# A change to a kernel

A Trainium2 kernel in Tile. Each change is traced through the code before it is run; then its result is given, and at the end why.

## The inputs

From the reference program:

~~~python
kernel_name = 'mk_macaron_d1_jaxref_r8_867f2d'
_drawn_inputs = setup_inputs
def setup_inputs(seed: int=0):
    np.random.seed(seed)
    _w = jnp.asarray
    def _L0_attn_setup():
        import jax, jax.numpy as jnp
        import numpy as np
        B, L, D = (2, 256, 128)
        H, HD = (16, 64)
        LD = 32
        key = jax.random.key(seed)
        ks = jax.random.split(key, 6)
        s = lambda fan_in: 1.0 / np.sqrt(fan_in)
        x_bld = jax.random.normal(ks[0], (B, L, D), dtype=jnp.float32)
        Wq = jax.random.normal(ks[1], (D, H, HD), dtype=jnp.float32) * s(D)
        Wkv_down = jax.random.normal(ks[2], (D, LD), dtype=jnp.float32) * s(D)
        Wk_up = jax.random.normal(ks[3], (LD, H, HD), dtype=jnp.float32) * s(LD)
        Wv_up = jax.random.normal(ks[4], (LD, H, HD), dtype=jnp.float32) * s(LD)
        Wout = jax.random.normal(ks[5], (H, HD, D), dtype=jnp.float32) * s(H * HD)
        return {'x_bld': x_bld, 'Wq': Wq, 'Wkv_down': Wkv_down, 'Wk_up': Wk_up, 'Wv_up': Wv_up, 'Wout': Wout}
    _L0_attn_in = _L0_attn_setup()
    def _L0_ffn_setup():
        import jax, jax.numpy as jnp
        import numpy as np
        INT4_QMAX = 7.0
        def simulate_quantize_int4(w):
            scale = jnp.max(jnp.abs(w)) / INT4_QMAX
            q = jnp.clip(jnp.round(w / scale), -8.0, 7.0)
            return q * scale
        key = jax.random.key(seed)
        k_x, k_w, k_bias, k_a, k_b = jax.random.split(key, 5)
        d_in, features, rank = (128, 128, 16)
        x = jax.random.normal(k_x, (4, 1024, d_in), dtype=jnp.float32)
        kernel = jax.random.normal(k_w, (d_in, features), dtype=jnp.float32)
        bias = jax.random.normal(k_bias, (features,), dtype=jnp.float32)
        a = jax.random.normal(k_a, (d_in, rank), dtype=jnp.float32) * (1.0 / np.sqrt(d_in))
        b = jax.random.normal(k_b, (rank, features), dtype=jnp.float32) * 0.01
        return {'x': x, 'kernel': kernel, 'bias': bias, 'a': a, 'b': b}
    _L0_ffn_in = _L0_ffn_setup()
    _d = {'L0_attn_x_bld': _L0_attn_in['x_bld'], 'L0_attn_Wq': _L0_attn_in['Wq'], 'L0_attn_Wkv_down': _L0_attn_in['Wkv_down'], 'L0_attn_Wk_up': _L0_attn_in['Wk_up'], 'L0_attn_Wv_up': _L0_attn_in['Wv_up'], 'L0_attn_Wout': _L0_attn_in['Wout'], 'L0_ffn_kernel': _L0_ffn_in['kernel'], 'L0_ffn_bias': _L0_ffn_in['bias'], 'L0_ffn_a': _L0_ffn_in['a'], 'L0_ffn_b': _L0_ffn_in['b']}
    _x0 = _d['L0_attn_x_bld']
    _d['L0_attn_x_bld'] = jax.random.normal(jax.random.fold_in(jax.random.key(seed), 1), (16, 512, 128), dtype=_x0.dtype)
    del _x0
    return _d
def setup_inputs(seed=0):
    import zlib
    import numpy as np
    out = dict(_drawn_inputs(seed))
    spreads = {}
    factors = {'L0_ffn_a': 8.0, 'L0_ffn_b': 8.0}
    for name, (base, spread) in spreads.items():
        noise = np.random.default_rng([zlib.crc32(name.encode()), seed]).standard_normal(out[name].shape)
        drawn = base * np.exp(spread * noise) if base else spread * noise
        out[name] = jnp.asarray(drawn.astype(out[name].dtype))
    for name, factor in factors.items():
        out[name] = (out[name] * factor).astype(out[name].dtype)
    return out
~~~

## The kernel

This version passes the check below. Parts that the changes do not touch are left out, as marked.

~~~python
from contextlib import ExitStack
import concourse.bass as bass
import concourse.tile as tile
from concourse import bass_isa, mybir
from concourse.bass import ts
from concourse.masks import make_causal_mask, make_identity
from concourse._compat import with_exitstack
F32 = mybir.dt.float32
BF16 = mybir.dt.bfloat16
AF = mybir.ActivationFunctionType
ALU = mybir.AluOpType
AX = mybir.AxisListType
PSUM = bass.MemoryType.PSUM
P = 128
EPS = 1e-5
MASK = -1e30
ROUND = 12582912.0
@with_exitstack
def macaron_kernel(
    ctx: ExitStack,
# ... lines 21 to 24 left out
    wk_t: bass.AP,
    wv_t: bass.AP,
    wout: bass.AP,
    ffn_w: bass.AP,
    ffn_bias: bass.AP,
    ffn_a_t: bass.AP,
    ffn_b: bass.AP,
    out: bass.AP,
):
    nc = tc.nc
    B, L, D = x.shape
    LD = wkv.shape[1]
    R = ffn_b.shape[0]
    HD = 64
    H = wq_t.shape[0] // HD
    NT = L // P
    NW = H * HD // P
    HG = P // LD
    NG = H // HG
    assert D == P and NT * P == L and L <= 512 and HG == 4 and H % HG == 0
    scale = HD**-0.5
    assert scale == 0.125
    const = ctx.enter_context(tc.tile_pool(name="const", bufs=1))
# ... lines 48 to 54 stand in the diff
    ps_o = ctx.enter_context(tc.tile_pool(name="ps_o", bufs=1, space=PSUM))
    ps_m = ctx.enter_context(tc.tile_pool(name="ps_m", bufs=1, space=PSUM))
    ctx.enter_context(tc.manual_schedule())
    nc.scalar.preload_act_table_set("natural_log_exp_and_others")
    def load_x(b):
        x_sb = io.tile([P, NT, D], F32, tag="x", name=f"x_{b}")
        nc.sync.dma_start(x_sb, x[b].rearrange("(t p) d -> p t d", p=P))
        return x_sb
    xs = {0: load_x(0)}
    w_sb = const.tile([P, D], F32, tag="w_sb", name="w_sb")
    nc.scalar.dma_start(w_sb, ffn_w)
    a_sb = const.tile([R, D], F32, tag="a_sb", name="a_sb")
    nc.scalar.dma_start(a_sb, ffn_a_t)
    b_sb = const.tile([R, D], F32, tag="b_sb", name="b_sb")
    nc.scalar.dma_start(b_sb, ffn_b)
    bias_sb = const.tile([P, D], F32, tag="bias_sb", name="bias_sb")
    nc.scalar.dma_start(bias_sb, ffn_bias.partition_broadcast(P))
    wkv_sb = const.tile([P, LD], F32, tag="wkv_sb", name="wkv_sb")
    nc.scalar.dma_start(wkv_sb, wkv)
    def load_heads(src, n, name):
        t = const.tile([P, NW, n], F32, tag=name, name=name)
        nc.sync.dma_start(t, src.rearrange("(t p) n -> p t n", p=P))
        return t
    wq_sb = load_heads(wq_t, D, "wq_sb")
    wk_sb = load_heads(wk_t, LD, "wk_sb")
    xs[1] = load_x(1)
    wv_sb = load_heads(wv_t, LD, "wv_sb")
    wo_sb = load_heads(wout, D, "wo_sb")
    ident = const.tile([P, P], F32, tag="ident", name="ident")
    make_identity(nc, ident)
    ones_b = const.tile([P, P], BF16, tag="ones_b", name="ones_b")
    nc.vector.memset(ones_b, 1.0)
    ones_f = const.tile([P, P], F32, tag="ones_f", name="ones_f")
    nc.vector.memset(ones_f, 1.0)
    terms = []
    for k in range(2):
        t3 = const.tile([P, NT, P], BF16, tag=f"terms{k}", name=f"terms{k}")
        nc.vector.memset(t3, 0.0)
        terms.append(t3)
    ident_b = const.tile([P, P], BF16, tag="ident_b", name="ident_b")
    nc.vector.tensor_copy(ident_b, ident)
    eye_b = const.tile([P, LD], BF16, tag="eye_b", name="eye_b")
    for h in range(HG):
        rows = slice(h * LD, (h + 1) * LD)
        nc.vector.tensor_copy(eye_b[rows, :], ident[rows, ts(h, LD)])
    eye2_b = const.tile([P, 2, LD], BF16, tag="eye2_b", name="eye2_b")
    for k in range(2):
        nc.vector.tensor_copy(eye2_b[:, k, :], eye_b)
    mask_w = const.tile([P, NT, P], BF16, tag="mask_w", name="mask_w")
    nc.gpsimd.memset(mask_w, 0.0)
    def masks():
        for h in range(HG):
            rows = slice(h * LD, (h + 1) * LD)
            nc.gpsimd.affine_select(
                mask_w[rows, :, :], mask_w[rows, :, :], pattern=[[-LD, NT], [1, P]],
                compare_op=ALU.is_ge, fill=MASK, base=0, channel_multiplier=-1,
            )
    idle = ps_o.tile([P, 512], F32, tag="o", name="idle")
    def keep_clock(n):
        for _ in range(n):
            nc.tensor.matmul(idle[:, :P], lhsT=ident, rhs=ident, start=True, stop=True)
    def split(v, n, name):
        c = const.tile([P, n], F32, tag=f"{name}_c", name=f"{name}_c")
        hi = const.tile([P, n], F32, tag=f"{name}_hi", name=f"{name}_hi")
        lo = const.tile([P, n], F32, tag=f"{name}_lo", name=f"{name}_lo")
        nc.vector.tensor_scalar(c, v, 4097.0, None, ALU.mult)
        nc.vector.tensor_tensor(hi, c, v, ALU.subtract)
        nc.vector.tensor_tensor(hi, c, hi, ALU.subtract)
        nc.vector.tensor_tensor(lo, v, hi, ALU.subtract)
        return hi, lo
    def divisor(den, name):
        rden = const.tile([P, 1], F32, tag=f"{name}_r", name=f"{name}_r")
        nc.vector.reciprocal(rden, den)
        nden = const.tile([P, 1], F32, tag=f"{name}_n", name=f"{name}_n")
        nc.vector.tensor_scalar(nden, den, -1.0, None, ALU.mult)
        return (rden, *split(nden, 1, f"{name}_sd"))
    def divide(num, den, n, name):
        rden, d_hi, d_lo = den
        q = const.tile([P, n], F32, tag=f"{name}_q", name=f"{name}_q")
        nc.vector.tensor_scalar(q, num, rden, None, ALU.mult)
        q_hi, q_lo = split(q, n, f"{name}_sq")
        rest = const.tile([P, n], F32, tag=f"{name}_e", name=f"{name}_e")
        nc.vector.scalar_tensor_tensor(rest, q_hi, d_hi, num, ALU.mult, ALU.add)
        nc.vector.scalar_tensor_tensor(rest, q_hi, d_lo, rest, ALU.mult, ALU.add)
        nc.vector.scalar_tensor_tensor(rest, q_lo, d_hi, rest, ALU.mult, ALU.add)
        nc.vector.scalar_tensor_tensor(rest, q_lo, d_lo, rest, ALU.mult, ALU.add)
        nc.vector.scalar_tensor_tensor(q, rest, rden, q, ALU.mult, ALU.add)
# ... lines 142 to 145 left out
    w_eff = const.tile([P, D], F32, tag="w_eff", name="w_eff")
    def largest_weight():
        wmax = const.tile([P, 1], F32, tag="wmax", name="wmax")
        nc.vector.tensor_reduce(wmax, w_sb, AX.X, ALU.max, apply_absolute_value=True)
        tp = ps_m.tile([P, 512], F32, tag="m", name="wmax_t")
        nc.tensor.transpose(tp[:1, :P], wmax, ident)
        top = const.tile([1, 1], F32, tag="wtop", name="wtop")
        nc.vector.tensor_reduce(top, tp[:1, :P], AX.X, ALU.max)
        row = const.tile([1, P], F32, tag="wrow", name="wrow")
        nc.vector.tensor_scalar(row, ones_f[:1, :], top, None, ALU.mult)
        tp = ps_m.tile([P, 512], F32, tag="m", name="wrow_t")
        nc.tensor.transpose(tp[:, :1], row, ident[:1, :1])
        wmax_all = const.tile([P, 1], F32, tag="wmax_all", name="wmax_all")
        nc.vector.tensor_copy(wmax_all, tp[:, :1])
        return wmax_all
    def quantised(qscale, ab):
        quant = divide(w_sb, divisor(qscale, "qw"), D, "qw")
        nc.vector.tensor_scalar(quant, quant, ROUND, -ROUND, ALU.add, ALU.add)
        nc.vector.tensor_scalar(quant, quant, 7.0, -8.0, ALU.min, ALU.max)
        nc.vector.tensor_scalar(quant, quant, qscale, None, ALU.mult)
        nc.vector.tensor_tensor(w_eff, ab[:, :D], quant, ALU.add)
        nc.vector.tensor_scalar(w_eff, w_eff, 0.5, None, ALU.mult)
    wqk = const.tile([P, NW, 2, LD], F32, tag="wqk", name="wqk")
    wqk_flat = wqk.rearrange("p t r c -> p (t r c)")
    wqk_ps = ps_s.tile([P, 2, 512], F32, tag="sx", name="wqk_ps")
    def query_weights():
        for t in range(NW):
            for r in range(2):
                rows = slice(r * HD, (r + 1) * HD)
                nc.tensor.matmul(
                    wqk_ps[:, r, ts(t, LD)], lhsT=wq_sb[rows, t, :], rhs=wk_sb[rows, t, :],
                    start=True, stop=True,
                )
    def query_weights_out():
        for r in range(2):
            nc.vector.tensor_scalar(
                wqk[:, :, r, :],
                wqk_ps[:, r, : NW * LD].rearrange("p (t c) -> p t c", c=LD),
                scale, None, ALU.mult,
            )
    wvo = const.tile([P, NG, D], F32, tag="wvo", name="wvo")
    def value_weights():
        for r in range(2):
            rows = slice(r * HD, (r + 1) * HD)
            acc = ps_m.tile([P, 512], F32, tag="m", name=f"wvo_ps{r}")
            for g in range(NG):
                for j in range(r, HG, 2):
                    nc.tensor.matmul(
                        acc[ts(j, LD), ts(g, D)], lhsT=wv_sb[rows, (g * HG + j) // 2, :],
                        rhs=wo_sb[rows, (g * HG + j) // 2, :], start=True, stop=True,
                    )
            for j in range(r, HG, 2):
                nc.vector.tensor_copy(
                    wvo[ts(j, LD), :, :], acc[ts(j, LD), : NG * D].rearrange("p (g d) -> p g d", d=D)
                )
            yield
    wkv4 = const.tile([P, HG, LD], F32, tag="wkv4", name="wkv4")
    wkv4_flat = wkv4.rearrange("p j c -> p (j c)")
    def latent_weights():
        for j in range(HG):
            nc.vector.tensor_copy(wkv4[:, j, :], wkv_sb)
    bias_bc = bias_sb.unsqueeze(1).to_broadcast([P, NT, D])
    def ln_stats(src, name, st, blocks):
        if "stats" not in st:
            st["stats"] = small.tile([P, NT, nc.vector.BN_STATS_DIM], F32, tag="stats", name=f"st_{name}")
            st["mv"] = small.tile([P, NT, 2], F32, tag="mv", name=f"mv_{name}")
        for t in blocks:
            nc.vector.bn_stats(st["stats"][:, t, :], src[:, t, :])
        for t in blocks:
            nc.vector.bn_aggr(st["mv"][:, t, :], st["stats"][:, t, :])
        if blocks[-1] == NT - 1:
            st["v"] = small.tile([P, NT], F32, tag="v", name=f"v_{name}")
            nc.vector.tensor_scalar(st["v"], st["mv"][:, :, 1], EPS, 1.0, ALU.add, ALU.mult)
    def ln_rstd(name, st):
        y = st["y"] = small.tile([P, NT], F32, tag="y", name=f"y_{name}")
        nc.scalar.activation(y, st["v"], AF.Ln)
        nc.scalar.activation(y, y, AF.Exp, scale=-0.5)
    def ln_apply(src, name, st):
        v, y = st["v"], st["y"]
        e = small.tile([P, NT], F32, tag="e", name=f"e_{name}")
        nc.vector.tensor_tensor(e, y, y, ALU.mult)
        nc.vector.tensor_tensor(e, e, v, ALU.mult)
        nc.vector.tensor_scalar(e, e, -0.5, 1.5, ALU.mult, ALU.add)
        nc.vector.tensor_tensor(y, y, e, ALU.mult)
        xn = st["xn"] = act2.tile([P, NT, D], F32, tag="xn", name=f"xn_{name}")
        for t in range(NT):
            nc.vector.tensor_scalar(
                xn[:, t, :], src[:, t, :], st["mv"][:, t, 0:1], st["y"][:, t : t + 1],
                ALU.subtract, ALU.mult,
            )
    def ln_turn(name, st, tag):
        tp = ps_m.tile([P, 512], F32, tag="m", name=f"tp_{name}")
        for t in range(NT):
            nc.tensor.transpose(tp[:, ts(t, P)], st["xn"][:, t, :], ident)
        xnt = st["t"] = act2.tile([P, L], F32, tag=tag, name=f"{tag}_{name}")
        nc.scalar.copy(xnt, tp[:, :L])
    def with_bias(src, name, engine):
# ... lines 243 to 252 stand in the diff
    def front(b, st):
        x_sb = xs.pop(b)
        if b + 2 < B:
            xs[b + 2] = load_x(b + 2)
        na, nb = f"a{b}", f"b{b}"
        a, c = {}, {}
        ln_stats(x_sb, na, a, (0, 1))
# ... lines 260 to 273 stand in the diff
        yield
        ln_stats(x1, nb, c, (2, 3))
        yield
        ln_rstd(nb, c)
        yield
        ln_apply(x1, nb, c)
        yield
        ln_turn(nb, c, "xnt_b")
# ... lines 282 to 482 stand in the diff
        return st["ot"]
    def reciprocals(st, g):
        rec = small.tile([P, HG * L // P], F32, tag="rec", name=f"rec_{st['b']}_{g}")
        nc.vector.reciprocal(rec, st["sums", g])
        recs = dram.tile([HG, L], F32, tag="recs", name=f"recs_{st['b']}_{g}")
        nc.sync.dma_start(recs.rearrange("h n -> (h n)").rearrange("(p n) -> p n", p=P), rec)
        rb = st["rb", g] = act2.tile([P, L], F32, tag="rb", name=f"rb_{st['b']}_{g}", bufs=3)
# ... lines 490 to 502 stand in the diff
                    yp[:, t, :], lhsT=st["ot"][:, g, ts(t, P)], rhs=wvo[:, g, :],
                    start=(g == 0 and t == 0), stop=(g == NG - 1), skip_group_check=True,
                )
        for g in range(NG - 1):
            project(g)
            yield
        project(NG - 1)
        x2 = io.tile([P, NT, D], F32, tag="x2", name=f"x2_{b}")
        stats = small.tile([P, NT, nc.vector.BN_STATS_DIM], F32, tag="stats", name=f"st_c{b}")
        mv = small.tile([P, NT, 2], F32, tag="mv", name=f"mv_c{b}")
        nc.vector.tensor_tensor(x2, yp, st["x1"], ALU.add)
        for t in range(NT):
            nc.vector.bn_stats(stats[:, t, :], x2[:, t, :])
        for t in range(NT):
            nc.vector.bn_aggr(mv[:, t, :], stats[:, t, :])
        v, y, e = (small.tile([P, NT], F32, tag=k, name=f"{k}_c{b}") for k in "vye")
        nc.vector.tensor_scalar(v, mv[:, :, 1], EPS, 1.0, ALU.add, ALU.mult)
        nc.scalar.activation(y, v, AF.Ln)
        nc.scalar.activation(y, y, AF.Exp, scale=-0.5)
        nc.vector.tensor_tensor(e, y, y, ALU.mult)
        nc.vector.tensor_tensor(e, e, v, ALU.mult)
        nc.vector.tensor_scalar(e, e, -0.5, 1.5, ALU.mult, ALU.add)
        nc.vector.tensor_tensor(y, y, e, ALU.mult)
        xn = act2.tile([P, NT, D], F32, tag="xn", name=f"xn_c{b}")
        xnt = act2.tile([P, NT, P], F32, tag="xnt_c", name=f"xnt_c_c{b}")
        tps = ps_s.tile([P, 2, 512], F32, tag="sx", name=f"tp_c{b}")
        fp = ps_o.tile([P, NT, D], F32, tag="o", name=f"fp_c{b}")
        x3 = io.tile([P, NT, D], F32, tag="x3", name=f"x3_c{b}")
        for t in range(NT):
            nc.vector.tensor_scalar(xn[:, t, :], x2[:, t, :], mv[:, t, 0:1], y[:, t : t + 1], ALU.subtract, ALU.mult)
        nc.vector.tensor_tensor(x2, x2, bias_bc, ALU.add)
        for t in range(NT):
            nc.tensor.transpose(tps[:, t // 2, ts(t % 2, P)], xn[:, t, :], ident)
        for u in range(2):
            nc.scalar.copy(xnt[:, ts(u, 2), :], tps[:, u, : 2 * P].rearrange("p (t n) -> p t n", n=P))
        for t in range(NT):
            nc.tensor.matmul(fp[:, t, :], lhsT=xnt[:, t, :], rhs=w_eff, start=True, stop=True)
        for u in range(2):
            nc.vector.tensor_tensor(x3[:, ts(u, 2), :], fp[:, ts(u, 2), :], x2[:, ts(u, 2), :], ALU.add)
            queue = nc.scalar if u else nc.sync
# ... lines 543 to 552 stand in the diff
    next(first)
    next(first)
    next(first)
    wmax_all = largest_weight()
    qscale = divide(wmax_all, seven, 1, "qs")
    query_weights()
    nc.vector.tensor_scalar(bias_sb, bias_sb, 0.5, None, ALU.mult)
    next(first)
    next(first)
    ab = ps_m.tile([P, 512], F32, tag="m", name="ab")
    nc.tensor.matmul(ab[:, :D], lhsT=a_sb, rhs=b_sb, start=True, stop=True)
    quantised(qscale, ab)
    keep_clock(14)
    next(first)
    next(first)
    next(first)
    next(first)
    next(first)
    query_weights_out()
    latent_weights()
    keep_clock(16)
    next(first)
    next(first)
    next(first)
# ... lines 577 to 584 stand in the diff
            todo.setdefault(base + x, []).append(gen)
    plan(first, 0, FIRST_STEPS)
    for b in range(1, B):
# ... lines 588 to 623 stand in the diff
    L0_attn_x_bld, L0_attn_Wq, L0_attn_Wkv_down, L0_attn_Wk_up, L0_attn_Wv_up, L0_attn_Wout,
    L0_ffn_kernel, L0_ffn_bias, L0_ffn_a, L0_ffn_b,
):
    import numpy as np
    import concourse.bacc as bacc
    from concourse.bass_utils import run_bass_kernel_spmd
    def heads_first(w):
        w = np.asarray(w)
        return w.reshape(w.shape[0], -1).T
    wout = np.asarray(L0_attn_Wout)
    bias = np.asarray(L0_ffn_bias)
    ins = {
        "x": L0_attn_x_bld,
        "wq_t": heads_first(L0_attn_Wq),
        "wkv": L0_attn_Wkv_down,
        "wk_t": heads_first(L0_attn_Wk_up),
        "wv_t": heads_first(L0_attn_Wv_up),
        "wout": wout.reshape(-1, wout.shape[2]),
        "ffn_w": L0_ffn_kernel,
        "ffn_bias": bias.reshape(1, -1),
        "ffn_a_t": np.asarray(L0_ffn_a).T,
        "ffn_b": L0_ffn_b,
# ... lines 646 to 648 left out
    for name, a in ins.items():
        a = np.ascontiguousarray(a)
        arrays[f"in_{name}_dram"] = a
        args.append(
            nc.dram_tensor(f"in_{name}_dram", a.shape, mybir.dt.from_np(a.dtype), kind="ExternalInput").ap()
        )
    shape = arrays["in_x_dram"].shape
    args.append(nc.dram_tensor("out_0_dram", shape, F32, kind="ExternalOutput").ap())
# ... lines 657 to 660 left out
~~~

## The check

Each version is built for the chip and then run in the instruction-level simulator with its race detector on. The run must end, and the outputs must be finite and agree with the reference within bounds. A version can fail by a data race, a semaphore race, a deadlock, NaN or inf, wrong values, a read of memory that it has not written, or a refusal by the build. The simulator fills memory that was never written with NaN and refuses most reads of bytes that still belong to an earlier tile. Tile gives a tile its slot at its first write; tiles of one tag take their slots in the order in which the code first writes them, while other ready work may be reordered; a deadlock over slots is found when the kernel is built.

## Change 1, to the kernel above

~~~diff
--- before.py
+++ after.py
@@ -48,7 +48,7 @@
     small = ctx.enter_context(tc.tile_pool(name="small", bufs=6))
     io = ctx.enter_context(tc.tile_pool(name="io", bufs=3))
     act2 = ctx.enter_context(tc.tile_pool(name="act2", bufs=2))
-    probs = ctx.enter_context(tc.tile_pool(name="probs", bufs=5))
+    probs = ctx.enter_context(tc.tile_pool(name="probs", bufs=2))
     dram = ctx.enter_context(tc.tile_pool(name="dram", bufs=4, space=bass.MemoryType.DRAM))
     ps_s = ctx.enter_context(tc.tile_pool(name="ps_s", bufs=2, space=PSUM))
     ps_t = ctx.enter_context(tc.tile_pool(name="ps_t", bufs=1, space=PSUM))
@@ -243,10 +243,15 @@
         xb = act2.tile([P, NT, D], F32, tag="xb", name=f"xb_{name}")
         engine.tensor_tensor(xb, src, bias_bc, ALU.add)
         return xb
+    def product(dst, w, mv, start=True, stop=True):
+        for h in range(HG):
+            nc.tensor.matmul(
+                dst[ts(h, LD), :], lhsT=w[:, ts(h, LD)], rhs=mv, start=start, stop=stop, skip_group_check=True
+            )
     def ffn(xnt, xb, name, tag, bufs):
         fp = ps_m.tile([P, NT, D], F32, tag="m", name=f"fp_{name}")
         for t in range(NT):
-            nc.tensor.matmul(fp[:, t, :], lhsT=xnt[:, ts(t, P)], rhs=w_eff, start=True, stop=True)
+            product(fp[:, t, :], xnt[:, ts(t, P)], w_eff)
         dst = io.tile([P, NT, D], F32, tag=tag, name=f"{tag}_{name}", bufs=bufs)
         nc.vector.tensor_tensor(dst, fp, xb, ALU.add)
         return dst
@@ -260,14 +265,18 @@
         yield
         ln_stats(x_sb, na, a, (2, 3))
         yield
+        if b:
+            xb = with_bias(x_sb, na, nc.gpsimd)
+            yield
         ln_rstd(na, a)
         yield
         ln_apply(x_sb, na, a)
         yield
         ln_turn(na, a, "xnt")
         yield
-        xb = with_bias(x_sb, na, nc.gpsimd if b else nc.vector)
-        yield
+        if not b:
+            xb = with_bias(x_sb, na, nc.vector)
+            yield
         x1 = st["x1"] = ffn(a["t"], xb, na, "x1", 6)
         yield
         ln_stats(x1, nb, c, (0, 1))
@@ -282,201 +291,239 @@
         xnt = c["t"]
         yield
         mp = ps_m.tile([P, 512], F32, tag="m", name=f"kt_ps_{b}")
-        nc.tensor.matmul(mp[:, :L], lhsT=wkv4_flat, rhs=xnt, start=True, stop=True)
+        product(mp[:, :L], wkv4_flat, xnt)
         kt = st["kt"] = act2.tile([P, L], F32, tag="kt", name=f"kt_{b}", bufs=3)
         nc.vector.tensor_copy(kt, mp[:, :L])
         yield
         qt = st["qt"] = act2.tile([P, NG, L], F32, tag="qt", name=f"qt_{b}", bufs=3)
         def query(g, mp):
-            nc.tensor.matmul(mp, lhsT=wqk_flat[:, ts(g, P)], rhs=xnt, start=True, stop=True)
+            product(mp, wqk_flat[:, ts(g, P)], xnt)
             nc.scalar.copy(qt[:, g, :], mp)
         if b:
             query(0, ps_m.tile([P, L], F32, tag="m", name=f"qt_ps_{b}_0"))
         else:
             query(0, ps_t.tile([P, 2, 512], F32, tag="tx", name=f"qt_ps_{b}_0")[:, 0, :])
         yield
+        query(1, ps_m.tile([P, L], F32, tag="m", name=f"qt_ps_{b}_1"))
+        yield
         mp = ps_m.tile([P, NT, LD], F32, tag="m", name=f"lat_ps_{b}")
         for t in range(NT):
-            nc.tensor.matmul(mp[:, t, :], lhsT=xnt[:, ts(t, P)], rhs=wkv_sb, start=True, stop=True)
+            product(mp[:, t, :], xnt[:, ts(t, P)], wkv_sb)
         lat = st["lat"] = act2.tile([P, NT, LD], F32, tag="lat", name=f"lat_{b}", bufs=3)
         nc.vector.tensor_copy(lat, mp)
         yield
-        for g in range(1, NG):
+        for g in range(2, NG):
             query(g, ps_m.tile([P, L], F32, tag="m", name=f"qt_ps_{b}_{g}"))
             yield
-    FRONT_STEPS = (-14, -13, -12, -8.5, -7, -2, 2, 4, 5, 6, 9.5, 11, 12, 14, 16, 18, 20, 22)
-    FIRST_STEPS = (1, 2, 6, 14)
-    SECOND_STEPS = (0, 0, 1, 1.5, 3, 3, 4, 5, 6, 7, 7.5, 9, 10, 12, 16, 18, 20, 22)
-    TAIL_STEPS = (4, 6, 8, 10, 16, 17, 18, 21.5, 22, 23, 24)
-    LAST_STEPS = (-4, -2, 0, 2, 2, 3, 4, 4.5, 6, 7, 8)
+    FRONT_STEPS = (-4, -3, -3, -2, 0.5, 1, 4, 5, 6, 6, 7.5, 9, 13, 14, 16, 17, 20, 23)
+    FIRST_STEPS = (1, 2, 7, 9)
+    SECOND_STEPS = (0, 0, 0, 1, 2.5, 3, 4, 5, 6, 6, 7.5, 8, 13, 14, 16, 17, 20, 23)
+    TAIL_STEPS = (5, 6, 7, 9, 10, 11, 12, 13.5, 15, 17, 19)
+    LAST_STEPS = (2, 3, 4, 4, 5, 5, 6, 6.5, 8, 8, 9)
     def tail(b, st):
         x2 = io.tile([P, NT, D], F32, tag="x2", name=f"x2_{b}")
+        c, nm = {}, f"c{b}"
         for t in range(NT):
             yp = ps_m.tile([P, D], F32, tag="m", name=f"yp_{b}_{t}")
             for g in range(NG):
-                nc.tensor.matmul(
-                    yp, lhsT=st["ot"][:, g, ts(t, P)], rhs=wvo[:, g, :],
-                    start=(g == 0), stop=(g == NG - 1),
-                )
+                product(yp, st["ot"][:, g, ts(t, P)], wvo[:, g, :], g == 0, g == NG - 1)
             nc.vector.tensor_tensor(x2[:, t, :], yp, st["x1"][:, t, :], ALU.add)
             yield
-        c, nm = {}, f"c{b}"
-        ln_stats(x2, nm, c, (0, 1))
-        yield
+            if t == 2:
+                ln_stats(x2, nm, c, (0, 1))
+                yield
         ln_stats(x2, nm, c, (2, 3))
         yield
         ln_rstd(nm, c)
         yield
         ln_apply(x2, nm, c)
         yield
+        ln_turn(nm, c, "xnt_c")
+        yield
         xb = with_bias(x2, nm, nc.gpsimd if b < B - 2 else nc.vector)
-        yield
-        ln_turn(nm, c, "xnt_c")
         yield
         x3 = ffn(c["t"], xb, nm, "x3", 3)
         nc.sync.dma_start(out[b].rearrange("(t p) d -> p t d", p=P), x3)
         yield
-    S_CHUNKS = (((3, 0),), ((1, 0), (0, 256)), ((2, 0),))
-    T_CHUNKS = (((0, 0, 256, 0), (1, 128, 128, 256)), ((0, 256, 256, 0), (1, 256, 256, 256)),
-                ((2, 256, 256, 0), (3, 384, 128, 256)))
-    T_COLS = (384, 512, 384)
-    def s_parts(sc, st, g, c, pair):
+    STEP = [(k, u, p) for u, k in ((0, 0), (0, 1), (0, 2), (1, 0), (1, 1)) for p in (0, 1)]
+    T_BLOCKS = (((0, 0, 512, 0),), ((3, 384, 128, 0), (1, 128, 384, P)))
+    def s_parts(sc, st, g, kind, u, pair):
         small_, large = [], []
+        diag = (sc[:, :, 384:].unsqueeze(2), sc[:, :, 256:].rearrange("p k (d n) -> p k d n", d=2),
+                sc.rearrange("p k (u n) -> p k u n", u=2)[:, :, :, P:])[kind]
         for s in range(NT):
             for k in range(2):
-                h = 2 * pair + k
-                rows = ts(h, LD)
-                if len(S_CHUNKS[c]) == 2:
-                    dst = sc[:, k, 128:384].rearrange("p (u n) -> p u n", u=2)[:, :, ts(s, LD)]
-                    eye = eye2_b[rows, :, :]
-                else:
-                    d = S_CHUNKS[c][0][0] * P
-                    dst = sc[:, k, d + s * LD : d + (s + 1) * LD]
-                    eye = eye_b[rows, :]
-                small_.append((dst, mask_w[rows, s, :], eye, s == 0, False))
-        for i, col in S_CHUNKS[c]:
-            for k0 in range(0, (i + 1) * P, 256):
-                n = min(256, (i + 1) * P - k0)
-                for k in range(2):
-                    rows = ts(2 * pair + k, LD)
-                    large.append((sc[:, k, col + k0 : col + k0 + n], st["qt"][rows, g, ts(i, P)],
-                                  st["kt"][rows, k0 : k0 + n], False, True))
-        return small_, large
-    def t_parts(sc, st, g, c, pair):
-        small_, large = [], []
-        for n_, (j, q0, n, col) in enumerate(T_CHUNKS[c]):
-            for k in range(2):
-                h = 2 * pair + k
-                small_.append((sc[:, k, col : col + n], ones_b[h * LD : h * LD + 3, :],
-                               st["rows", g][h * LD : h * LD + 3, q0 : q0 + n], n_ == 0, n_ == 1))
+                rows = ts(2 * pair + k, LD)
+                small_.append((diag[:, k, :, ts(s, LD)], mask_w[rows, s, :],
+                               eye2_b[rows, : diag.shape[2], :], s == 0, False))
+        for i, v, col in (((3, u, 0),), ((2, u, 0), (0, u, 384)), ((1, 0, 0), (1, 1, 256)))[kind]:
+            n = (i + 1) * P
             for k in range(2):
                 rows = ts(2 * pair + k, LD)
-                large.append((sc[:, k, col : col + n], st["kt"][rows, ts(j, P)],
-                              st["qt"][rows, g, q0 : q0 + n], False, n_ == 0))
-        return small_[:2], large + small_[2:]
-    def burst(s_unit, t_unit, odd):
+                large.append((sc[:, k, col : col + n], st["qt"][rows, g + v, ts(i, P)], st["kt"][rows, :n],
+                              False, True))
+        return small_, large
+    def t_parts(sc, st, g, kind, u, pair):
+        small_, large = [], []
+        for k in range(2):
+            h = 2 * pair + k
+            rows = ts(h, LD)
+            bank = sc[:, k, :]
+            if kind < 2:
+                for n_, (j, q0, n, col) in enumerate(T_BLOCKS[kind]):
+                    small_.append((bank[:, col : col + n], ones_b[h * LD : h * LD + 3, :],
+                                   st["rows", g + u][h * LD : h * LD + 3, q0 : q0 + n], n_ == 0, False))
+                    large.append((bank[:, col : col + n], st["kt"][rows, ts(j, P)],
+                                  st["qt"][rows, g + u, q0 : q0 + n], False, True))
+            else:
+                both = bank.rearrange("p (b u n) -> p u b n", b=2, u=2)
+                for v in range(2):
+                    small_.append((both[:, v], ones_b[h * LD : h * LD + 3, :],
+                                   st["rows", g + v][h * LD : h * LD + 3, 256:].rearrange("p (b n) -> p b n", b=2),
+                                   v == 0, False))
+                large.append((both, st["kt"][rows, ts(2, P)],
+                              st["qt"][rows, g : g + 2, 256:].rearrange("p u (b n) -> p u b n", b=2), False, True))
+        half = len(small_) // 2
+        small_ = [x for two in zip(small_[:half], small_[half:]) for x in two]
+        half = len(large) // 2
+        return small_, [x for two in zip(large[:half], large[half:]) for x in two]
+    def probabilities(st, g, kind):
+        if ("pt", kind, g) not in st:
+            st["pt", kind, g] = probs.tile(
+                [P, 2, 4, 2, P], F32, tag=f"pt{kind}", name=f"pt{kind}_{st['b']}_{g}", bufs=1 if kind == 2 else 2
+            )
+        return st["pt", kind, g]
+    def burst(s_at, t_at, r):
+        kind, u, pair = STEP[r]
         lists = []
-        if t_unit:
-            st, g, c, pair = t_unit
-            pool, tag = (ps_s, "sx") if odd and not s_unit else (ps_t, "tx")
-            tx = pool.tile([P, 2, 512], F32, tag=tag, name=f"tx_{st['b']}_{g}_{c}_{pair}")
-            lists.append(t_parts(tx, *t_unit))
-        if s_unit:
-            st, g, c, pair = s_unit
-            sx = ps_s.tile([P, 2, 512], F32, tag="sx", name=f"sx_{st['b']}_{g}_{c}_{pair}")
-            lists.append(s_parts(sx, *s_unit))
-        for kind in range(2):
-            seqs = [x[kind] for x in lists]
+        if t_at:
+            st, g = t_at
+            pool, tag = (ps_s, "sx") if r % 2 and not s_at else (ps_t, "tx")
+            tx = pool.tile([P, 2, 512], F32, tag=tag, name=f"tx_{st['b']}_{g}_{r}")
+            lists.append(t_parts(tx, st, g, kind, u, pair))
+        if s_at:
+            st, g = s_at
+            sx = ps_s.tile([P, 2, 512], F32, tag="sx", name=f"sx_{st['b']}_{g}_{r}")
+            lists.append(s_parts(sx, st, g, kind, u, 1 - pair))
+        for size in range(2):
+            seqs = [x[size] for x in lists]
             for i in range(0, max(map(len, seqs), default=0), 2):
                 for seq in seqs:
                     for dst, w, mv, first, last in seq[i : i + 2]:
                         nc.tensor.matmul(dst, lhsT=w, rhs=mv, start=first, stop=last, skip_group_check=True)
-        if s_unit:
-            st, g, c, pair = s_unit
+        if s_at:
+            st, g = s_at
             if ("nmax", g) not in st:
-                st["nmax", g] = small.tile([P, NT, HG], F32, tag="nmax", name=f"nmax_{st['b']}_{g}")
-            for i, col in S_CHUNKS[c]:
+                st["nmax", g] = small.tile([P, 2, NT, HG], F32, tag="nmax", name=f"nmax_{st['b']}_{g}")
+            nmax = st["nmax", g]
+            heads = ts(1 - pair, 2)
+            if kind < 2:
+                for i, col in (((3, 0),), ((2, 0), (0, 384)))[kind]:
+                    nc.vector.tensor_reduce(
+                        nmax[:, u, i, heads], sx[:, :, col : col + (i + 1) * P], AX.X, ALU.max, negate=True
+                    )
+            else:
                 nc.vector.tensor_reduce(
-                    st["nmax", g][:, i, ts(pair, 2)], sx[:, :, col : col + (i + 1) * P], AX.X, ALU.max,
-                    negate=True,
+                    nmax[:, :, 1, heads], sx.rearrange("p k (u n) -> p u k n", u=2), AX.X, ALU.max, negate=True
                 )
-        if t_unit:
-            st, g, c, pair = t_unit
-            if pair == 0:
-                st["pt", g, c] = probs.tile([P, HG, 512], F32, tag="pt", name=f"pt_{st['b']}_{g}_{c}")
-            pt = st["pt", g, c][:, ts(pair, 2), :]
-            n = T_COLS[c]
-            nc.scalar.activation(pt[:, :, :n], tx[:, :, :n], AF.Exp)
-            if c != 1:
-                diag = pt.rearrange("p h (u n) -> p h u n", u=2)[:, :, :, :P]
-                nc.gpsimd.affine_select(
-                    diag, diag, pattern=[[0, 2], [0, 2], [1, P]], compare_op=ALU.is_ge, fill=0.0,
-                    base=0, channel_multiplier=-1,
-                )
-    def maxima(st, g, k):
-        t3 = terms[k].rearrange("p i (h c) -> p i h c", c=LD)
-        left = st["nmax", g]
-        for r in range(3):
-            nc.gpsimd.tensor_copy(t3[:, :, :, r], left)
-            if r < 2:
-                rest = small.tile([P, NT, HG], F32, tag=f"rest{r}", name=f"rest{r}_{st['b']}_{g}")
-                nc.gpsimd.tensor_tensor(rest, left, t3[:, :, :, r], ALU.subtract)
+        if t_at:
+            st, g = t_at
+            pt = probabilities(st, g + (u if kind < 2 else 0), kind)[:, pair]
+            nc.scalar.activation(
+                pt.rearrange("p b k n -> p k b n"), tx.rearrange("p k (b n) -> p k b n", n=P), AF.Exp
+            )
+            diag = pt[:, : (1 if kind == 0 else 2)].rearrange("p b k n -> p (b k) n")
+            nc.gpsimd.affine_select(
+                diag, diag, pattern=[[0, diag.shape[1]], [1, P]], compare_op=ALU.is_ge,
+                fill=0.0, base=0, channel_multiplier=-1,
+            )
+    def maxima(st, g, u):
+        t3 = terms[u].rearrange("p i (h c) -> p i h c", c=LD)
+        left = st["nmax", g][:, u]
+        for k in range(3):
+            nc.gpsimd.tensor_copy(t3[:, :, :, k], left)
+            if k < 2:
+                rest = small.tile([P, NT, HG], F32, tag=f"rest{k}", name=f"rest{k}_{st['b']}_{g + u}")
+                nc.gpsimd.tensor_tensor(rest, left, t3[:, :, :, k], ALU.subtract)
                 left = rest
-    def maxima_t(st, g, k):
-        tp = ps_m.tile([P, NT, P], F32, tag="m", name=f"mt_{st['b']}_{g}")
+    def maxima_t(st, g, u):
+        tp = ps_m.tile([P, NT, P], F32, tag="m", name=f"mt_{st['b']}_{g + u}")
         for i in range(NT):
-            for h in range(HG):
-                nc.tensor.matmul(tp[ts(h, LD), i, :], lhsT=terms[k][:, i, ts(h, LD)], rhs=ident_b, start=True, stop=True)
-        rows = st["rows", g] = act2.tile([P, NT * P], BF16, tag="rows", name=f"rows_{st['b']}_{g}", bufs=3)
-        nc.scalar.copy(rows, tp.rearrange("p i q -> p (i q)"))
-    def add_blocks(st, g, c, pair):
-        n = 256 if c == 1 else P
+            product(tp[:, i, :], terms[u][:, i, :], ident_b)
+        rows = st["rows", g + u] = act2.tile([P, L], BF16, tag="rows", name=f"rows_{st['b']}_{g + u}", bufs=4)
+        nc.vector.tensor_copy(rows, tp.rearrange("p i q -> p (i q)"))
+    def add_01(st, g, pair):
         if pair == 0:
-            st["both", g, c] = probs.tile([P, HG, n], F32, tag=f"both{n}", name=f"both_{st['b']}_{g}_{c}", bufs=2 if c == 1 else 3)
-        heads = ts(pair, 2)
-        pt = st["pt", g, c][:, heads, :]
-        q = 256 - n
-        nc.gpsimd.tensor_tensor(st["both", g, c][:, heads, :], pt[:, :, q : q + n], pt[:, :, 256 : 256 + n], ALU.add)
-    def values(st, g, c):
-        half = 0 if c == 0 else 1
-        if c < 2:
-            st["o_ps"] = ps_o.tile([P, 512], F32, tag="o", name=f"o_{st['b']}_{g}_{half}")
-        o_ps, pt = st["o_ps"], st["pt", g, c]
-        parts = [(0, st["lat"][:, j, :], pt[:, :, col : col + n], q0 - 256 * half) for j, q0, n, col in T_CHUNKS[c]]
-        if direct(st, g):
-            parts += [(256, ones_f[:, :LD], src, q) for _, _, src, q in parts]
-        else:
-            both = st["both", g, c]
-            if c != 1:
-                parts.append((256, ones_f[:, :LD], pt[:, :, :P], 0))
-            parts.append((256, ones_f[:, :LD], both, 256 - both.shape[2]))
-        for n_, (col, w, src, q) in enumerate(parts):
-            n = src.shape[2]
+            st["b01", g] = probs.tile([P, 2, 3, 2, P], F32, tag="b01", name=f"b01_{st['b']}_{g}")
+        nc.gpsimd.tensor_tensor(
+            st["b01", g][:, pair], st["pt", 0, g][:, pair, 1:], st["pt", 1, g][:, pair, 1:], ALU.add
+        )
+    def add_23(st, g, u):
+        both = st["b23", g + u] = probs.tile([P, 2, 2, P], F32, tag="b23", name=f"b23_{st['b']}_{g + u}", bufs=1)
+        nc.gpsimd.tensor_tensor(both, st["pt", 2, g][:, :, 2 + u], st["pt", 1, g + u][:, :, 0], ALU.add)
+    PIECES = {"0a": ((0, 0, 2, 0, 0),), "0b": ((0, 2, 4, 0, 256),), "1a": ((1, 1, 3, 1, 128),),
+              "1b": ((1, 3, 4, 1, 384), (1, 0, 1, 3, 384)), "2": ((2, 0, 4, 2, 256),)}
+    def pieces(st, g, u, which):
+        for kind, lo, hi, j, q in PIECES[which]:
+            if kind < 2:
+                tile_ = st["pt", kind, g + u][:, :, lo:hi]
+            else:
+                tile_ = st["pt", 2, g].rearrange("p r (b u) k n -> p r u b k n", u=2)[:, :, u]
+            yield [tile_[:, h // 2, :, h % 2, :] for h in range(HG)], j, q, P * tile_.shape[2]
+    def values(st, g, u, *parts):
+        if parts[0] == "0a":
+            st["o_ps", u] = ps_o.tile([P, 512], F32, tag="o", name=f"o_{st['b']}_{g + u}")
+        o_ps = st["o_ps", u]
+        for which in parts:
+            for heads, j, q, n in pieces(st, g, u, which):
+                for h in range(HG):
+                    nc.tensor.matmul(
+                        o_ps[ts(h, LD), q : q + n].rearrange("p (b n) -> p b n", n=P),
+                        lhsT=st["lat"][:, j, :], rhs=heads[h],
+                        start=which == "0a", stop=True, skip_group_check=True,
+                    )
+        if parts[-1] == "2":
+            st["osb", g + u] = act2.tile([P, L], F32, tag="osb", name=f"osb_{st['b']}_{g + u}", bufs=4)
+            nc.scalar.copy(st["osb", g + u], o_ps)
+    def sums(st, g, u):
+        b, g1 = st["b"], g + u
+        s_ps = ps_o.tile([P, 512], F32, tag="o", name=f"s_{b}_{g1}")
+        tiles = ((st["pt", 0, g1][:, :, :1], 0), (st["b01", g1], P), (st["pt", 2, g][:, :, u : u + 1], 256),
+                 (st["b23", g1].unsqueeze(2), 384))
+        for n_, (tile_, q) in enumerate(tiles):
             for h in range(HG):
                 nc.tensor.matmul(
-                    o_ps[ts(h, LD), col + q : col + q + n], lhsT=w, rhs=src[:, h, :],
-                    start=(c < 2 and n_ == 0), stop=(c != 1), skip_group_check=True,
+                    s_ps[ts(h, LD), q : q + P * tile_.shape[2]].rearrange("p (b n) -> p b n", n=P),
+                    lhsT=ones_f[:, :LD], rhs=tile_[:, h // 2, :, h % 2, :],
+                    start=n_ == 0, stop=True, skip_group_check=True,
                 )
-        if c == 1:
-            return
-        if direct(st, g):
-            outputs(st, g, half)
-            return
-        if half == 0:
-            st["osb", g] = act2.tile([P, 2, 512], F32, tag="osb", name=f"osb_{st['b']}_{g}", bufs=4)
-        nc.scalar.copy(st["osb", g][:, half, :], o_ps)
-        if half:
-            sums = dram.tile([HG, 2, 256], F32, tag="sums", name=f"sums_{st['b']}_{g}")
-            for h in range(HG):
-                nc.sync.dma_start(sums[h : h + 1], st["osb", g][h * LD : h * LD + 1, :, 256:])
-            st["sums", g] = small.tile([P, HG * L // P], F32, tag="sum", name=f"sum_{st['b']}_{g}")
-            nc.sync.dma_start(st["sums", g], sums.rearrange("h u n -> (h u n)").rearrange("(p n) -> p n", p=P))
+        ssb = act2.tile([P, L], F32, tag="ssb", name=f"ssb_{b}_{g1}", bufs=3)
+        nc.scalar.copy(ssb, s_ps)
+        sums_d = dram.tile([HG, L], F32, tag="sums", name=f"sums_{b}_{g1}")
+        for h in range(HG):
+            nc.sync.dma_start(sums_d[h : h + 1], ssb[h * LD : h * LD + 1, :])
+        st["sums", g1] = small.tile([P, HG * L // P], F32, tag="sum", name=f"sum_{b}_{g1}")
+        nc.sync.dma_start(st["sums", g1], sums_d.rearrange("h n -> (h n)").rearrange("(p n) -> p n", p=P))
     def direct(st, g):
         return st["b"] == B - 1 and g >= NG - 2
-    def outputs(st, g, half):
-        rec = act2.tile([P, 256], F32, tag="late", name=f"late_{g}_{half}")
-        nc.vector.reciprocal(rec, st["o_ps"][:, 256:])
-        nc.vector.tensor_tensor(turned(st)[:, g, ts(half, 256)], st["o_ps"][:, :256], rec, ALU.mult)
+    def outputs(st, g, u, half, bank):
+        g1 = g + u
+        p0, p1, p2 = st["pt", 0, g1], st["pt", 1, g1], st["pt", 2, g].rearrange("p r (b u) k n -> p r u b k n", u=2)[:, :, u]
+        if half == 0:
+            parts = [(p0[:, :, :2], 0, 0), (p1[:, :, 1:2], 1, P)]
+        else:
+            parts = [(p0[:, :, 2:], 0, 0), (p1[:, :, 2:], 1, 0), (p2, 2, 0), (p1[:, :, :1], 3, P)]
+        for col, first in ((0, True), (256, False)):
+            for n_, (tile_, j, q) in enumerate(parts):
+                for h in range(HG):
+                    nc.tensor.matmul(
+                        bank[ts(h, LD), col + q : col + q + P * tile_.shape[2]].rearrange("p (b n) -> p b n", n=P),
+                        lhsT=ones_f[:, :LD] if col else st["lat"][:, j, :], rhs=tile_[:, h // 2, :, h % 2, :],
+                        start=first and n_ == 0, stop=True, skip_group_check=True,
+                    )
+        rec = act2.tile([P, 256], F32, tag="late", name=f"late_{g1}_{half}")
+        nc.vector.reciprocal(rec, bank[:, 256:])
+        nc.vector.tensor_tensor(turned(st)[:, g1, ts(half, 256)], bank[:, :256], rec, ALU.mult)
     def turned(st):
         if "ot" not in st:
             st["ot"] = act2.tile([P, NG, L], F32, tag="ot", name=f"ot_{st['b']}")
@@ -490,13 +537,10 @@
         for h in range(HG):
             nc.sync.dma_start(rb[ts(h, LD), :], recs[h : h + 1, :].partition_broadcast(LD))
     def normalise(st, g):
-        nc.gpsimd.tensor_tensor(
-            turned(st)[:, g, :].rearrange("p (u n) -> p u n", u=2), st["osb", g][:, :, :256],
-            st["rb", g].rearrange("p (u n) -> p u n", u=2), ALU.mult,
-        )
+        nc.gpsimd.tensor_tensor(turned(st)[:, g, :], st["osb", g], st["rb", g], ALU.mult)
     def last_tail(st):
         b = st["b"]
-        yp = ps_m.tile([P, NT, D], F32, tag="m", name=f"yp_{b}")
+        yp = ps_s.tile([P, 2, 512], F32, tag="sx", name=f"yp_{b}")[:, 0, :].rearrange("p (t d) -> p t d", d=D)
         def project(g):
             for t in range(NT):
                 nc.tensor.matmul(
@@ -543,10 +587,9 @@
             queue.dma_start(out[b].rearrange("(t p) d -> p t d", p=P)[:, ts(u, 2), :], x3[:, ts(u, 2), :])
         yield
     states = [{"b": b} for b in range(B)]
-    groups = [(states[b], g) for b in range(B) for g in range(NG)]
+    groups = [(states[b], g) for b in range(B) for g in range(0, NG, 2)]
     N = len(groups)
-    STEPS = 6
-    LAG = 10
+    STEPS = len(STEP)
     first = front(0, states[0])
     masks()
     keep_clock(6)
@@ -577,8 +620,8 @@
     next(first)
     def at(n):
         return groups[n] if 0 <= n < N else None
-    WINDOW = NG * STEPS
-    LAST = N * STEPS + LAG
+    WINDOW = NG // 2 * STEPS
+    LAST = (N + 1) * STEPS
     todo = {}
     def plan(gen, base, steps):
         for x in steps:
@@ -588,36 +631,60 @@
         plan(front(b, states[b]), (b - 1) * WINDOW, SECOND_STEPS if b == 1 else FRONT_STEPS)
     for b in range(B - 1):
         plan(tail(b, states[b]), (b + 2) * WINDOW, LAST_STEPS if b == B - 2 else TAIL_STEPS)
-    plan(value_weights(), 0, (21, 23))
+    plan(value_weights(), 0, (25, 26))
     plan(last_tail(states[B - 1]), LAST, (0, 0, 1, 1))
+    VALUES = {3: (0, "0a"), 4: (0, "0b"), 5: (0, "1a"), 6: (0, "1b"), 7: (0, "2"), 9: (1, "0a"),
+              0: (1, "0b"), 1: (1, "1a", "1b", "2")}
     for step in range(LAST + 2):
         slot, r = divmod(step, STEPS)
-        t_slot, t_r = divmod(step - LAG, STEPS)
-        s_at, t_at = at(slot), at(t_slot)
-        pair = r % 2
+        s_at, t_at, p_at, n_at = (at(slot - k) for k in range(4))
+        def parts(when):
+            gens = todo.pop(when, ())
+            for gen in gens:
+                next(gen, None)
+            return bool(gens)
+        parts(step - 0.5)
+        if s_at and r == 6:
+            maxima(*s_at, 0)
+        if t_at and r == 0:
+            maxima(*t_at, 1)
         if s_at or t_at:
-            for gen in todo.pop(step - 0.5, ()):
-                next(gen, None)
-            burst((*s_at, r // 2, 1 - pair) if s_at else None, (*t_at, t_r // 2, pair) if t_at else None, pair)
-        m_at, p_at, n_at = at(slot - 1), at(t_slot - 1), at(t_slot - 2)
-        if m_at and r == 0:
-            maxima(*m_at, slot % 2)
+            burst(s_at, t_at, r)
         if t_at and not direct(*t_at):
-            add_blocks(*t_at, t_r // 2, pair)
-        if t_r == 1 and p_at:
-            values(*p_at, 2)
-        if t_r == 4 and p_at and not direct(*p_at):
-            reciprocals(*p_at)
-        if t_r == 3 and n_at and not direct(*n_at):
-            normalise(*n_at)
-        if t_at and t_r in (3, 5):
-            values(*t_at, t_r // 2 - 1)
-        if m_at and r == 1:
-            maxima_t(*m_at, slot % 2)
-        parts = todo.pop(step, ())
-        for gen in parts:
-            next(gen, None)
-        if not t_at and not parts:
+            st, g = t_at
+            kind, u, pair = STEP[r]
+            if kind == 1:
+                add_01(st, g + u, pair)
+            if r == 5:
+                add_23(st, g, 0)
+            if r == 9:
+                add_23(st, g, 1)
+        for at_, when_r, when_n, u in ((p_at, 1, None, 0), (p_at, None, 4, 0), (p_at, 6, 9 if slot == N else None, 1), (n_at, None, 1, 1)):
+            if at_ and not direct(*at_) and not (at_ is n_at and slot > N):
+                st, g = at_
+                if r == when_r:
+                    reciprocals(st, g + u)
+                if r == when_n:
+                    normalise(st, g + u)
+        if s_at and r == 8:
+            maxima_t(*s_at, 0)
+        if t_at and r == 2:
+            maxima_t(*t_at, 1)
+        some = r in (3, 9) and parts(step)
+        if r in VALUES:
+            u, *which = VALUES[r]
+            at_ = t_at if r > 2 else p_at
+            if at_ and not direct(*at_):
+                values(*at_, u, *which)
+        for at_, when, u in ((t_at, 8, 0), (p_at, 2, 1)):
+            if at_ and r == when and not direct(*at_):
+                sums(*at_, u)
+        if t_at and direct(*t_at) and r in (5, 7):
+            outputs(*t_at, 0, r // 7, ps_o.tile([P, 512], F32, tag="o", name=f"o_last_{r}"))
+        if p_at and direct(*p_at):
+            bank = ps_t.tile([P, 2, 512], F32, tag="tx", name="o_last_t")[:, 0, :] if r else ps_o.tile([P, 512], F32, tag="o", name="o_last_o")
+            outputs(*p_at, 1, r, bank)
+        if not parts(step) and not some and not t_at:
             keep_clock(1)
     assert not todo
 def kernel(
~~~

### Trace

**Step 1. Hunks.**
- Pool `probs` default bufs goes 5→2.
- New `product` splits each 128-column matmul into four 32-column ones. `ffn`, `kt`, `query`, `lat` and `tail` use it.
- `front` does `xb` earlier for b>0 and `query(1)` before `lat`. The step tables change.
- `tail` interleaves its statistics.
- `s_parts`, `t_parts` and `burst` take two groups at once. New tiles are `pt0/pt1/pt2`, `b01`, `b23`, `ssb`. `osb` halves, `rows` gets bufs 4, `nmax` doubles.
- `values`, `sums`, `outputs` and `normalise` are rewritten.
- `last_tail` takes `yp` from `ps_s`.
- The main loop has 10 steps per pair of groups and new call times.

**Step 2. Space.** With NT=4, HG=4, NG=4, L=512:
- Old `probs`: 5·8192 + 2·4096 + 3·2048 = 55296 bytes per partition.
- New `probs`: 2·8192 + 2·8192 + 8192 + 2·6144 + 2048 = 55296.
- `osb` goes 16384→8192, `ssb` adds 6144, `rows` adds 1024, `nmax` adds 6·64 = 384.
- The net is −640 bytes against a version that builds. Even if small tiles are padded to 128 bytes, `nmax` grows from 64 to exactly 128.
- The PSUM pools are unchanged: 4+2+1+1 = 8 banks.

**Step 3. `product`.** `dst[ts(h, LD), :]` starts at partition 32h and `w[:, ts(h, LD)]` supplies the matching 32 columns. Does `start` on each h spoil a neighbour? The PSUM page of the Trainium skill says that clearing is per bank and written quadrant, so each h clears only its own. In `tail`, `g == 0` starts every quadrant once and g=1..3 add. In `ffn`, block t+1 clears bits of block t, but block t gets no further additions.

**Step 4. Counts.** `front` yields 18 times. `FRONT_STEPS` and `SECOND_STEPS` have 18 entries. For b=0, 3+2+5+3+1 = 14 calls come before the loop and `FIRST_STEPS` adds 4. `tail` yields 5+6 = 11 times, and both of its tables have 11. Half steps are popped at `parts(step - 0.5)`. The latest key is 331, and the loop ends after 331, so `assert not todo` holds.

**Step 5. Are queries ready?** For b=0: q0 before the loop, q1 at step 1, `lat` at 2, q2 at 7, q3 at 9. First reads: q1 at step 4 (kind 2), q2 at 10, q3 at 14, `lat` at 13. For general b, `kt`, q0, q1, `lat`, q2, q3 come at base+13, 14, 16, 17, 20, 23. The first S burst is at base+20, q2 is read at base+30 and `lat` at base+33. All are written first.

**Step 6. S blocks.** Kind 0 is row block 3 over 512 columns, diagonal at 384. Kind 1 is block 2 at 0..384 and block 0 at 384..512, so `256:` split in two gives both diagonals. Kind 2 is block 1 for u=0,1 at 0 and 256, diagonals at 128 and 384. Only `s == 0` starts. Later mask pieces find clear bits and overwrite; `large` adds on the diagonal and overwrites elsewhere. Bank k receives only row tile `2 * pair + k`, so no bank sees two row tiles. `tensor_reduce` outputs [P,2] or [P,2,2], matching `nmax`.

**Step 7. Maxima.** u=0 needs i=3 (r0,1), i=2,0 (r2,3), i=1 (r4,5), and `maxima` runs at r6. u=1 is complete at r9 and runs at r0 of the next slot. `rows[g]` is made at r8 and first read at next r0. `rows[g+1]` is made at r2 and first read by kind 2 at r4. No early read.

**Step 8. T blocks.** Kind 0: key 0, queries 0..512. Kind 1: key 3 at block 0, key 1 at blocks 1..3. Kind 2: key 2, blocks ordered (b,u). The kind 2 destination `both` is [128,2,2,128] with three free dimensions, and the moving view has the same free dimensions. Is that too many? Three free dimensions fit the 4-D operand layout on the SBUF page of the Trainium skill, and 512 elements stay in one bank. The zip reordering keeps each bank's starting matmul first. All 512 columns are written before `Exp`. The triangular blocks are 0; 0,1; and 0,1 for the three kinds, as `diag` selects. GpSimd touches only SBUF here.

**Step 9. Sums and values.** `PIECES` place key 0 at 0 and 256, key 1 at 128 and 384, key 3 at 384, key 2 at 256. Only "0a" starts; "0b" overwrites cleared bits. "1a" covers 128..384, all written by then. `b01` covers 128..512, `pt2` block u is query block 2, and `b23` is block 3. The sums equal the full causal column counts. Head h is `[:, h // 2, :, h % 2, :]`, matching the pair and k written.

**Step 10. Slots with one buffer.**
- `pt2`: first write r4, last reads next r1 (`values`) and r2 (`sums`), next write r4.
- `b23`: u0 written r5, read r8; u1 written r9, read next r2; next write r5.
- `pt0`: (g) is last read at r8, its slot reused at next r0; (g+1) is last read at next r2, reused at r6.
- `pt1`: (g+1) is last read at next r1, its slot needed at r8.
- `b01`: (g) written r2, read r8, reused at next r2; (g+1) written r8, read next r2.
- `ps_o`: o(u0) r3–r7, sums r8, o(u1) r9–r1, sums r2.

Every release precedes the reuse in code order, so no cycle forms.

**Step 11. `idle` in the same `ps_o` slot.** Can `keep_clock(1)` write it after tag "o" moved on? It needs `not t_at`. That is slot 0, before any other "o" tile, and slot 33. At 330 and 331 `parts(step)` returns True because `last_tail` is planned there. No late write.

**Step 12. Other tiles.** `xb`: the front takes it at relative 17 (until 24) and the tail at 17 (until 19). The next takes are at 37, so two slots suffice. `osb` lives from 7 to 14 and 11 to 21 with four slots. `x1` lives about 65 steps with six slots at one per 20.

**Step 13. `ot` before projection.** For batch b, normalises fall at 20b+24, 31, 34, 41. The tail starts at 20b+45, or at 322 for b=14, whose last normalise is at 321. For b=15, group 30 uses `slot == N`: u0 at 324, u1 at 329. Group 31 has `outputs` at 325, 327, 330, 331. Projections 0,1 run at 330 and 2,3 at 331, after the outputs of the same step. `value_weights` ends at 26, before 45.

**Step 14. Last banks.** `yp` holds one `sx` slot and `tps` the other. S bursts have ended and the odd T tiles in `sx` are already drained by `Exp`. `outputs` reads PSUM through one input, with `rec` in SBUF.

**Step 15. Forecast.** No fault follows from the printed lines. The riskiest access is the single-buffer `pt2` shared by two groups; it closes because `sums(*at_, u)` at r=2 precedes the kind 2 burst at r=4. The second is the four-dimensional matmul output `both`. A pass is expected, with small doubt about builder limits on that view.

Verdict before the run: it passes the check (chance of passing: 86 in 100).

### Result

The version passed the check. It also gave the right result on a Trainium2 chip.

## Why change 1 passed

A near version read memory that it had not written, or went out of bounds:

~~~text
RuntimeError: Attempt to read data for sbuf tensor ot_15_17586 (id: 1343) accessed memory that's potentially conflicting with
  - ot_13_15588 (line 529, id: 1207)
~~~

From that version to this one:

~~~diff
--- before.py
+++ after.py
@@ -660,6 +660,6 @@
             if r == 9:
                 add_23(st, g, 1)
-        for at_, when_r, when_n, u in ((p_at, 1, None, 0), (p_at, None, 4, 0), (p_at, 6, None, 1), (n_at, None, 1, 1)):
-            if at_ and not direct(*at_):
+        for at_, when_r, when_n, u in ((p_at, 1, None, 0), (p_at, None, 4, 0), (p_at, 6, 9 if slot == N else None, 1), (n_at, None, 1, 1)):
+            if at_ and not direct(*at_) and not (at_ is n_at and slot > N):
                 st, g = at_
                 if r == when_r:
~~~

The place closest to breaking is `ot` for the last batch. `last_tail` is planned at `LAST, (0, 0, 1, 1)`. With N = 32 and LAST = 330, `project(0)` and `project(1)` run at step 330, and projections 2 and 3 at 331.

Group 30 is `(states[15], 0)`. The ordinary rule normalises its u = 1 half when the group is `n_at` and r is 1, which is slot 33, step 331. The entry `(p_at, 6, 9 if slot == N else None, 1)` moves this to slot 32, r = 9, step 329. `not (at_ is n_at and slot > N)` drops the later duplicate.

The near version has `None` there, so `project(1)` reads `ot[:, 1, :]` one step before `normalise` writes it. `ot` has two slots, so `ot_15` takes the slot of `ot_13`. Other parts of `ot_15` are written by then, but the bytes of group 1 still belong to `ot_13`. The message names exactly these two tiles.

The deciding rule, that the simulator refuses most reads of bytes that still belong to an earlier tile, comes from the description of the check, and the message shows it for this read. The order of write and read comes from the code. The passing run covers simulator and chip; the near version on a chip is not run.

The trace in hindsight. Step 13 decided it: "u0 at 324, u1 at 329", with projections 0 and 1 at 330. Those numbers recount correctly, and they close the fault that the near version shows. Step 15 ranks `pt2` as the riskiest access, though the thinner margin was this one step between 329 and 330. The result settles the doubt in step 15 about the builder taking the matmul output `both` with three free dimensions. It also settles the space question of step 2.

To carry over. When a software-pipelined loop is regrouped and its final consumer is planned at a fixed step, list for the last groups the step of every write into the consumed tile and compare it with the step of each read. A stage that normally runs one slot later can fall behind the drain.
